# A change to a kernel

A Trainium2 kernel in raw Bass. Each change is traced through the code before it is run; then its result is given, and at the end why.

## The inputs

The reference program's inputs, by name, type and shape:

~~~text
x: float32 [32, 128, 128]
ctx_1024: float32 [32, 77, 128]
mask_Bx1xSxS2_ff1: float32 [32, 1, 128, 77]
L0_attn_Wq: float32 [128, 128]
L0_attn_Wk: float32 [128, 128]
L0_attn_Wv: float32 [128, 128]
L0_attn_Wo: float32 [128, 128]
L0_attn_gn_weight: float32 [128]
L0_attn_gn_bias: float32 [128]
L0_xattn_wq_w: float32 [128, 128]
L0_xattn_wq_b: float32 [128]
L0_xattn_wk_w: float32 [128, 128]
L0_xattn_wk_b: float32 [128]
L0_xattn_wv_w: float32 [128, 128]
L0_xattn_wv_b: float32 [128]
L0_xattn_wo_w: float32 [128, 128]
L0_xattn_wo_b: float32 [128]
L0_ffn_ln1_g: float32 [128]
L0_ffn_ln1_b: float32 [128]
L0_ffn_attn_w: float32 [128, 128]
L0_ffn_ln2_g: float32 [128]
L0_ffn_ln2_b: float32 [128]
L0_ffn_gate_w: float32 [8, 128]
L0_ffn_gate_proj: float32 [8, 512, 128]
L0_ffn_up_proj: float32 [8, 512, 128]
L0_ffn_down_proj: float32 [8, 128, 512]
L1_attn_W_write: float32 [128, 128]
L1_attn_W_read: float32 [128, 128]
L1_attn_decay: float32 []
L1_attn_log_alpha: float32 []
L1_xattn_Wq: float32 [128, 128]
L1_xattn_Wk: float32 [128, 128]
L1_xattn_Wv: float32 [128, 128]
L1_xattn_Wp: float32 [128, 128]
L1_xattn_bp: float32 [128]
L1_xattn_lq1: float32 [4]
L1_xattn_lk1: float32 [4]
L1_xattn_lq2: float32 [4]
L1_xattn_lk2: float32 [4]
L1_xattn_subln_w: float32 [8]
L1_ffn_Wg: float32 [8, 128]
L1_ffn_W1: float32 [8, 256, 128]
L1_ffn_W2: float32 [8, 128, 256]
L1_ffn_W3: float32 [8, 256, 128]
~~~

## The kernel

This version passes the check below. Parts that the changes do not touch are left out, as marked.

~~~python
import math
from contextlib import ExitStack
import concourse.bass as bass
import numpy as np
from concourse import mybir
F32 = mybir.dt.float32
ALU = mybir.AluOpType
ACT = mybir.ActivationFunctionType
AX = mybir.AxisListType
RMAX = bass.bass_isa.ReduceOp.max
P = 128
class Engines:
    ORDER = ("sync", "tensor", "vector", "scalar", "gpsimd")
    def __init__(self, nc, ctx):
        self.nc, self.ctx = nc, ctx
        self.queue = {e: [] for e in self.ORDER}
        self.progress, self.count, self.last = {}, {}, {}
    def sem(self, name):
        return self.ctx.enter_context(self.nc.semaphore(name))
    def stage(self, name):
        for e in self.ORDER[1:]:
            self.progress[e] = self.sem(f"{name}_{e}_done")
            self.count[e] = 0
    def do(self, engine, what, *waits, tell=True):
        step = [[w for w in waits if w is not None], what, None, 1]
        self.queue[engine].append(step)
        if not tell:
            return None
        self.count[engine] += 1
        step[2] = self.progress[engine]
        token = (self.progress[engine], self.count[engine])
        self.last[engine] = token
        return token
    def dma(self, engine, name, out, in_, *waits, **how):
        s = self.sem(f"{name}_landed")
        self.queue[engine].append([[w for w in waits if w is not None],
                                   lambda e: e.dma_start(out, in_, **how), s, 16])
        return (s, 16)
    def wait(self, engine, *waits):
        self.queue[engine].append([[w for w in waits if w is not None], None, None, 0])
    def join(self):
        ends = dict(self.last)
        for e in self.ORDER:
            self.wait(e, *[t for f, t in ends.items() if f != e])
    def emit(self, block):
        def body(name):
            def run(eng):
                seen = {}
                for waits, what, s, by in self.queue[name]:
                    for ws, value in waits:
                        if seen.get(id(ws), 0) < value:
                            eng.wait_ge(ws, value)
                            seen[id(ws)] = value
                    if what is not None:
                        ins = what(eng)
                        if s is not None:
                            ins.then_inc(s, by)
# ... lines 58 to 62 left out
def build(nc, D, out):
    NB, S, C = D["x_tok"].shape[1], D["x_T"].shape[2], D["x_T"].shape[0]
    SK = D["ctx_T"].shape[2]
    GB = 4
    NG = NB // GB
    GN = GB * S
    EPS = 1e-5
    NE0, I0 = D["gate_T"].shape[1], D["gate_T"].shape[2]
    NE1, I1 = D["w1_T"].shape[1], D["w1_T"].shape[2]
    CAP = NB * S // NE1
    NEG = 1e9
    with ExitStack() as ctx:
        def sb(name, shape, dt=F32, scope=ctx):
            return scope.enter_context(nc.sbuf_tensor(name, shape, dt))
        E = Engines(nc, ctx)
        do = E.do
        ps = ctx.enter_context(nc.psum_tensor("ps", [P, 8, 512], F32))
# ... lines 80 to 88 left out
        gates = sb("gates_sb", [P, 2, 8])
# ... lines 90 to 97 left out
        minus_half = sb("minus_half", [P, P])
        EW = max(2 * NE0 * I0 + NE0 * I0, 2 * NE1 * I1 + NE1 * I1)
        expert_w = sb("expert_w", [P, EW])
        PJ = {n: i for i, n in enumerate(PROJ)}
        CO = {n: i for i, n in enumerate(COLS)}
        W = lambda n: proj[:, PJ[n], :]
# ... lines 104 to 136 left out
        t_half = do("gpsimd", lambda e: e.memset(minus_half[:, :], -0.5))
        t_pad = do("gpsimd", lambda e: e.memset(x_Tp[:, 0:8], 0.0))
        def keep_busy(bank, times, *waits, n=512):
            for _ in range(times):
                do("tensor", lambda e: e.matmul(ps[:, bank, 0:n], filler[:, 0:P], filler[:, 0:n],
                                                start=True, stop=True), t_filler, *waits, tell=False)
        def group(G):
            return slice(G * GB, (G + 1) * GB)
        def layer_stats(G, ready):
            t = ready
            for b in range(G * GB, (G + 1) * GB):
                t = do("vector", lambda e, b=b: e.bn_stats(stats[:, b, :], x_tok[:, b, :]), ready)
            for b in range(G * GB, (G + 1) * GB):
                t2 = do("vector", lambda e, b=b: e.bn_aggr(mv[:, b, :], stats[:, b, :]), t)
            g = group(G)
            t3 = do("gpsimd", lambda e: e.tensor_scalar(veps[:, g], mv[:, g, 1], EPS, None, ALU.add), t2)
            return do("gpsimd", lambda e: e.tensor_tensor(rstd[:, g], veps[:, g], minus_half[:, 0:GB], ALU.pow),
                      t3, t_half)
        def residual(G, summand, ready, times=1.0):
            g = group(G)
            t = do("vector", lambda e: e.scalar_tensor_tensor(x_tok[:, g, :], x_tok[:, g, :], times, summand,
                                                              ALU.mult, ALU.add), ready, l_xtok)
            return t, layer_stats(G, t)
        def normalize(G, ready, dst=None, *waits):
            dst = x_tok if dst is None else dst
            for i, b in enumerate(range(G * GB, (G + 1) * GB)):
                o = dst[:, b, :] if dst is x_tok else dst[:, i, :]
                t = do("vector", lambda e, b=b, o=o: e.tensor_scalar(
                    o, x_tok[:, b, :], mv[:, b, 0:1], rstd[:, b:b + 1], ALU.subtract, ALU.mult), ready, *waits)
            return t
        def turn(src, bank, *waits):
            for i in range(GB):
                t = do("tensor", lambda e, i=i, tile=src(i): e.transpose(ps[:, bank, i * S:(i + 1) * S], tile, ident),
                       *waits, l_mats, tell=i == GB - 1)
            return t
        def bank4(bank):
            return ps[:, bank, :].rearrange("p (b c) -> p b c", b=GB)
        def renew_xT(G, ready, bank, bank_free):
            t = turn(lambda i: x_tok[:, G * GB + i, :], bank, ready, bank_free)
            return do("scalar", lambda e: e.copy(x_T[:, group(G), :], bank4(bank)), t)
        def output():
            for G in range(NG):
                stores.append(E.dma("sync", f"out{G}", out[:, group(G), :], x_tok[:, group(G), :], x_done[G]))
        stores = []
        rows_d = nc.dram_tensor("choice_rows", (NB * S, C), F32, kind="Internal").ap()
        sums_d = nc.dram_tensor("choice_sums", (NB * S, C), F32, kind="Internal").ap()
# ... lines 183 to 186 left out
        NH, HD = 8, C // 8
# ... lines 188 to 201 left out
        group_used = [None] * (NG + 1)
        def ret_project(G, which):
            nonlocal free7
            s = G % 2
# ... lines 206 to 260 left out
        def ret_turn(G):
            for b in range(G * GB, (G + 1) * GB):
                t3 = do("vector", lambda e, b=b: e.bn_stats(ystat[:, b, :], yT[:, b, :]), y_copied[G])
            return t3
# ... lines 265 to 268 left out
        for u in range(n_u + 2):
            if u < n_u:
                ret_scores(u)
            if u % 8 in (1, 2, 3) and u // 8 + 1 < NG:
                ret_project(u // 8 + 1, u % 8 - 1)
            if u >= 1 and u - 1 < n_u:
                ret_values(u - 1)
            if u % 8 == 4 and u >= 8:
                ret_turn(u // 8 - 1)
        t = ret_turn(NG - 1)
        for b in range(NB):
            t2 = do("vector", lambda e, b=b: e.bn_aggr(ymv[:, b, :], ystat[:, b, :]), t)
        mean_h, delta, dvar, v_h, y_scale, y_bias, tmp = [small[:, i, :] for i in range(7)]
        t3 = do("tensor", lambda e: e.matmul(ps[:, 6, 0:NB], headavg, ymv[:, :, 0], start=True, stop=True), t2)
        t4 = do("vector", lambda e: e.tensor_copy(mean_h, ps[:, 6, 0:NB]), t3)
        t5 = do("vector", lambda e: e.tensor_tensor(delta, ymv[:, :, 0], mean_h, ALU.subtract), t4)
        t6 = do("vector", lambda e: e.tensor_tensor(dvar, delta, delta, ALU.mult), t5)
        t7 = do("vector", lambda e: e.tensor_tensor(dvar, dvar, ymv[:, :, 1], ALU.add), t6)
        t8 = do("tensor", lambda e: e.matmul(ps[:, 6, 0:NB], headavg, dvar, start=True, stop=True), t7)
        t9 = do("vector", lambda e: e.tensor_scalar(v_h, ps[:, 6, 0:NB], EPS, None, ALU.add), t8)
        t10 = do("gpsimd", lambda e: e.tensor_tensor(tmp, v_h, minus_half[:, 0:NB], ALU.pow), t9, t_half)
        t11 = do("vector", lambda e: e.tensor_scalar(y_scale, tmp, col("gn_w"), None, ALU.mult), t10, l_cols)
        t12 = do("vector", lambda e: e.tensor_tensor(delta, mean_h, y_scale, ALU.mult), t11)
        t13 = do("vector", lambda e: e.tensor_scalar(y_bias, delta, -1.0, col("gn_b"), ALU.mult, ALU.add), t12)
        bank_free = [None] * 8
        pend = [None] * NG
        affine = [None] * NG
        def ret_affine(G):
            for b in range(G * GB, (G + 1) * GB):
                affine[G] = do("scalar", lambda e, b=b: e.activation(
                    yT[:, b, :], yT[:, b, :], ACT.Identity, scale=y_scale[:, b:b + 1],
                    bias=y_bias[:, b:b + 1]), t13)
        ret_affine(0)
        for G in range(NG + 2):
# ... lines 303 to 318 left out
        def cross_attention(name, differential):
            scope = ExitStack()
            E.stage(name)
            NA = 2 if differential else 1
            NK = 4 * NA
            UH = 8
            VD = 8
            ND, NPB = 4, 6
# ... lines 327 to 353 left out
            NW = 2 * NB
            Q_FACTOR = 1.0 / (NEG * math.sqrt(8.0))
            FILL = 3
# ... lines 357 to 361 left out
            def before(tokens, i):
                return tokens[i] if i >= 0 else None
            def project(G, which):
# ... lines 365 to 367 left out
                if which == 0:
                    t = do("tensor", lambda e: e.matmul(ps[:, 7, :], W(name + "_q"), x_T[:, group(G), :],
                                                        start=True, stop=True), free7)
                    if differential:
                        free7 = do("scalar", lambda e: e.mul(qT[:, s, :], ps[:, 7, :], 0.5), t, old)
                    else:
                        free7 = do("scalar", lambda e: e.activation(
                            qT[:, s, :], ps[:, 7, :], ACT.Identity, scale=Q_FACTOR, bias=qbias[:, 0:1]),
                            t, old, t_qbias)
                elif which == 1:
                    kin = ctx_T[:, group(G), :]
                    kp = ps[:, 7, 0:GB * SK]
                    t = do("tensor", lambda e: e.matmul(kp, W(name + "_k"), kin, start=True, stop=True),
                           free7, l_ctx)
                    src = kp.rearrange("p (b k) -> p b k", b=GB)
                    for j in range(NK):
                        dst = kB[:, s, j, :, :]
                        pick = picks[:, (6 if differential else 2) + j:(7 if differential else 3) + j]
                        if differential:
                            free7 = do("scalar", lambda e, dst=dst, pick=pick: e.activation(
                                dst, src, ACT.Copy, scale=pick), t, old)
                        else:
                            bias = kbias[:, j:j + 1]
                            free7 = do("scalar", lambda e, dst=dst, pick=pick, bias=bias: e.activation(
                                dst, src, ACT.Identity, scale=pick, bias=bias), t, old, t_kbias)
                else:
                    for i in range(GB):
                        t = do("tensor", lambda e, i=i: e.matmul(
# ... lines 396 to 398 left out
                    for i in range(GB):
                        flat = vX[:, s, i, :, :, :].rearrange("p g j c -> p g (j c)")
                        dst = bass.AP(tensor=flat.tensor, offset=flat.offset,
                                      ap=[list(flat.ap[0]), [128, 4], [40, 4], [1, VD]])
                        src = ps[0:SK, 7, i * C:(i + 1) * C].rearrange("p (g j d) -> p g j d", g=4, d=VD)
                        free7 = do("scalar", lambda e, dst=dst, src=src: e.copy(dst, src), t, old, t_zero)
                ready[G][which] = free7
            def score_products(u):
                w, att = divmod(u, NA)
                b, half = divmod(w, 2)
                G, i = divmod(b, GB)
                s = G % 2
                bp = 2 * (u % 2)
                keep_busy(bp, FILL, qk_free[u % 2])
                for q in range(2):
                    g = 2 * half + q
                    t = do("tensor", lambda e, g=g, q=q: e.matmul(
                        ps[:, bp + q, 0:4 * SK].rearrange("p (j k) -> p j k", j=4),
                        qT[32 * g:32 * g + 32, s, i * S:(i + 1) * S],
                        kB[32 * g:32 * g + 32, s, 4 * att:4 * att + 4, i, :], start=True, stop=True),
                        qk_free[u % 2], *ready[G], tell=q == 1)
                scored[u] = t
                if half == 1 and i == GB - 1:
                    qk_last[G] = t
# ... lines 423 to 448 left out
            def exponentials(u):
                exp_done[u] = do("scalar", lambda e: e.activation(
                    pS[:, u % NPB, :, :], dS[:, u % ND, :, :], ACT.Exp, scale=1.0 if differential else -NEG),
                    soft[u], before(p_used, u - NPB))
# ... lines 453 to 477 left out
            def turn_p(w):
                nonlocal pt_free
                for h in range(UH):
                    t = do("tensor", lambda e, h=h: e.transpose(
                        ps[0:SK, 4 + h // 4, (h % 4) * S:(h % 4 + 1) * S], nS[:, w % 3, h, :], ident),
                        n_done[w], pt_free, tell=h == UH - 1)
                turned[w] = t
                pt_free = pt_ready[w] = do("scalar", lambda e: e.copy(
                    pT[:, w % 2, :, :].rearrange("p (g h) q -> p g (h q)", g=2), ps[0:SK, 4:6, :]),
                    t, before(av_done, w - 2))
# ... lines 488 to 516 left out
            def rms(G):
                nonlocal free7
                s = G % 2
                t = do("tensor", lambda e: e.matmul(ps[:, 7, :], mean8, sq[:, s, :], start=True, stop=False),
                       c_done[G], free7, tell=False)
                for i in range(GB):
                    t = do("tensor", lambda e, i=i: e.matmul(
                        ps[:, 7, i * S:(i + 1) * S], lsq[:, s, i, :], ident, start=False, stop=i == GB - 1),
                        lsq_done[G], tell=i == GB - 1)
                free7 = t = do("scalar", lambda e: e.activation(rr[:, s, :], ps[:, 7, :], ACT.Ln), t, cN_used[s])
                rms_done[G] = do("scalar", lambda e: e.activation(rr[:, s, :], rr[:, s, :], ACT.Exp, scale=-0.5), t)
            rms_done = [None] * NG
            def scaled_context(G):
                s = G % 2
                c_done[G] = do("vector", lambda e: e.scalar_tensor_tensor(
                    cN[:, s, :], cT[:, s, :], sub_w[:, 0:1], rr[:, s, :], ALU.mult, ALU.mult), rms_done[G], t_sub, cN_used[s])
            def context_out(G):
                nonlocal free7
                s = G % 2
                src = cN if differential else cT
                for i in range(GB):
                    t = do("tensor", lambda e, i=i: e.matmul(
                        ps[:, 7, i * C:(i + 1) * C], src[:, s, i * S:(i + 1) * S], W(name + "_o"),
                        start=True, stop=True), c_done[G], free7, tell=i == GB - 1)
                cT_used[s] = cN_used[s] = out_done[G] = t
            def output_bias(G):
                b = rows[:, (1 if differential else 0):(2 if differential else 1), :].broadcast_to([P, GB, C])
                g = group(G)
                biased[G] = do("gpsimd", lambda e: e.tensor_tensor(x_tok[:, g, :], x_tok[:, g, :], b, ALU.add),
                               x_done[G], l_rows)
            def add_up(G):
                nonlocal free7
                E.wait("vector", biased[G])
                free7, pend[G] = residual(G, bank4(7), out_done[G])
            out_done, biased = [None] * NG, [None] * NG
            def finish(G):
                x_done[G] = normalize(G, pend[G])
            def renew(G):
                nonlocal free7
                free7 = xT_done[G] = renew_xT(G, x_done[G], 7, free7)
                if differential:
                    for what, to, done in (("rows", rows_d, row_store), ("sums", sums_d, sum_store)):
                        done.append(E.dma("sync", f"x1_{what}{G}", to[G * GN:(G + 1) * GN, :].rearrange(
                            "(b t) c -> t b c", b=GB), x_tok[:, group(G), :], x_done[G]))
# ... lines 561 to 588 left out
            OUT = 7 if differential else 6
            LN, LT, LV = (1 if differential else 2), 3, 4
# ... lines 591 to 630 left out
        def moe_top2():
            scope = ExitStack()
            E.stage("moe")
            NT = 2 * NB + NE0
            NX = 4
            rows_d = nc.dram_tensor("moe_rows", (NB * S, C), F32, kind="Internal").ap()
            y_d = nc.dram_tensor("moe_y", (2 * NB * S, C), F32, kind="Internal").ap()
# ... lines 638 to 646 left out
            h_done, tT_used, n2_used = [None] * NG, [None] * 2, [None] * 3
            def stats_of(src, G, ready, *waits):
                for i in range(GB):
                    t = do("vector", lambda e, i=i, tile=src(i): e.bn_stats(stats[:, G * GB + i, :], tile), ready, *waits)
                for i in range(GB):
                    t2 = do("vector", lambda e, i=i: e.bn_aggr(mv[:, G * GB + i, :], stats[:, G * GB + i, :]), t)
                g = group(G)
                t3 = do("gpsimd", lambda e: e.tensor_scalar(veps[:, g], mv[:, g, 1], EPS, None, ALU.add), t2)
                return do("gpsimd", lambda e: e.tensor_tensor(rstd[:, g], veps[:, g], minus_half[:, 0:GB],
                                                              ALU.pow), t3, t_half)
            def normal(dst, src, G, ready, *waits):
                for i in range(GB):
                    b = G * GB + i
                    t = do("vector", lambda e, b=b, to=dst(i), tile=src(i): e.tensor_scalar(
                        to, tile, mv[:, b, 0:1], rstd[:, b:b + 1], ALU.subtract, ALU.mult), ready, *waits)
                return t
            turned1, turned2, n_done = [None] * NG, [None] * NG, [None] * NG
            def norm1(G):
                s = G % 2
                n_done[G] = normal(lambda i: n1[:, s, i, :], lambda i: x_tok[:, G * GB + i, :], G, l1_done[G],
                                   n1_used[s])
            def turn1(G):
                s = G % 2
                n1_used[s] = t = turn(lambda i: n1[:, s, i, :], s, n_done[G], free[s])
                free[s] = turned1[G] = do("scalar", lambda e: e.activation(
                    nT[:, s, :, :], bank4(s), ACT.Identity, scale=col("ln1_g"), bias=col("ln1_b")), t, nT_used[s])
            def product1(G):
                s = G % 2
                for i in range(GB):
                    t4 = do("tensor", lambda e, i=i: e.matmul(ps[:, 2 + s, i * C:(i + 1) * C], nT[:, s, i, :],
                                                              W("attn_w"), start=True, stop=True),
                            turned1[G], free[2 + s], tell=i == GB - 1)
                nT_used[s] = t4
            def sum1(G):
                s = G % 2
                g = group(G)
                t4 = nT_used[s]
                h_done[G] = t5 = do("vector", lambda e: e.tensor_tensor(
                    hB[:, G % 3, :, :], bank4(2 + s), x_tok[:, g, :], ALU.add), t4)
                free[2 + s] = xh_done[G] = do("vector", lambda e: e.scalar_tensor_tensor(
                    x_tok[:, g, :], x_tok[:, g, :], 2.0, bank4(2 + s), ALU.mult, ALU.add), t5)
                l2_done[G] = stats_of(lambda i: hB[:, G % 3, i, :], G, h_done[G])
            def norm2(G):
                n_done[G] = t = normal(lambda i: n2[:, G % 3, i, :], lambda i: hB[:, G % 3, i, :], G, l2_done[G],
                                       row_store[G - 3] if G >= 3 else None, turned2[G - 3] if G >= 3 else None)
                row_store[G] = E.dma("sync", f"rows{G}", rows_d[G * GN:(G + 1) * GN, :].rearrange(
                    "(b t) c -> t b c", b=GB), n2[:, G % 3, :, :], t)
            def turn2(G):
                s = G % 2
                t = turned2[G] = turn(lambda i: n2[:, G % 3, i, :], 4 + s, n_done[G], free[4 + s])
                free[4 + s] = tT_ready[s] = do("scalar", lambda e: e.activation(
                    tT[:, s, :], ps[:, 4 + s, :], ACT.Identity, scale=col("ln2_g"), bias=col("ln2_b")), t, tT_used[s])
            def logits_of(G):
                s = G % 2
                for i in range(GB):
                    t = do("tensor", lambda e, i=i: e.matmul(
                        ps[:, 6, (G * GB + i) * 8:(G * GB + i) * 8 + 8], tT[:, s, i * S:(i + 1) * S],
                        gates[:, 0, :], start=True, stop=True), tT_ready[s], l_gates, tell=i == GB - 1)
                tT_used[s] = t
                return t
# ... lines 707 to 733 left out
            lo = sb("rt_lo", [P, 2, NB], scope=r_scope)
            tl = sb("rt_tiles", [P, 6, NE0], scope=r_scope)
            cmp32 = sb("rt_cmp", [P, NE0, NB], scope=r_scope)
            cmpT = sb("rt_cmpT", [1, NT, NE0], scope=r_scope)
            exp_f = sb("rt_exp_f", [1, NT], scope=r_scope)
            hotL = sb("rt_hotL", [P, 8, P], mybir.dt.float16, scope=r_scope)
            hotH = sb("rt_hotH", [P, 8, NT], mybir.dt.float16, scope=r_scope)
            inv = sb("rt_inv", [P, 6, NT], scope=r_scope)
            v = lambda f, *w: do("vector", f, *w)
            B3 = [P, NB, NE0]
            eio = iotas[:, 0:NE0].unsqueeze(1).broadcast_to(B3)
            over_e = lambda x: x.unsqueeze(2).broadcast_to(B3)
            over_b = lambda x: x.unsqueeze(1).broadcast_to(B3)
            flat = lambda x: x.rearrange("p b e -> p (b e)")
            logits, oh1, oh2, rest = lg[:, :, :], wk[:, 0, :, :], wk[:, 1, :, :], wk[:, 2, :, :]
            tmp0, tmp1, scanA, scanB = wk[:, 3, :, :], wk[:, 4, :, :], wk[:, 5, :, :], wk[:, 6, :, :]
            a = v(lambda e: e.tensor_copy(lg[:, :, :], ps[:, 6, 0:NB * 8].rearrange("p (b e) -> p b e", b=NB)), t_logits)
            def first_max(src, onehot, top, a):
                a = v(lambda e: e.tensor_reduce(top, src, AX.X, ALU.max), a)
                a = v(lambda e: e.tensor_tensor(tmp0, src, over_e(top), ALU.is_lt), a)
                a = v(lambda e: e.scalar_tensor_tensor(tmp1, tmp0, 100.0, eio, ALU.mult, ALU.add), a, l_picks)
                a = v(lambda e: e.tensor_reduce(hi[:, 0, :], tmp1, AX.X, ALU.min), a)
                return v(lambda e: e.tensor_tensor(onehot, eio, over_e(hi[:, 0, :]), ALU.is_equal), a)
            a = first_max(logits, oh1, sc[:, 0, :], a)
            a = v(lambda e: e.scalar_tensor_tensor(flat(rest), flat(oh1), -3.0e38, flat(logits), ALU.mult, ALU.add), a)
            a = first_max(rest, oh2, sc[:, 1, :], a)
            a = v(lambda e: e.tensor_tensor(tmp0, oh1, oh2, ALU.add), a)
            tb = do("tensor", lambda e: e.matmul(ps[:, 0, 0:NB * 8], below, flat(tmp0), start=True, stop=True), a)
            tt = do("tensor", lambda e: e.matmul(ps[:, 1, 0:NB * 8], ones, flat(tmp0), start=True, stop=True), a)
            totals = ps[:, 1, 0:NB * 8].rearrange("p (b e) -> p b e", b=NB)
            within = ps[:, 0, 0:NB * 8].rearrange("p (b e) -> p b e", b=NB)
            a = v(lambda e: e.tensor_tensor(lo[:, 0, :], sc[:, 1, :], sc[:, 0, :], ALU.subtract), a)
            ex = do("scalar", lambda e: e.activation(lo[:, 1, :], lo[:, 0, :], ACT.Exp), a)
            a = v(lambda e: e.tensor_copy(scanA, totals), tt)
            src, dst, sh = scanA, scanB, 1
            while sh < NB:
                v(lambda e, s=src, d=dst, sh=sh: e.tensor_copy(d[:, 0:sh, :], s[:, 0:sh, :]), a)
                a = v(lambda e, s=src, d=dst, sh=sh: e.tensor_tensor(
                    d[:, sh:NB, :], s[:, sh:NB, :], s[:, 0:NB - sh, :], ALU.add), a)
                src, dst, sh = dst, src, 2 * sh
            incl = src
            count, ntile, base, base2 = [tl[:, i, :] for i in range(4)]
            a = v(lambda e: e.tensor_scalar(count, incl[:, NB - 1, :], 1.0 / P, None, ALU.mult), a)
            a = v(lambda e: e.tensor_tensor(cmp32[:, :, :], iotas[:, 0:NB].unsqueeze(1).broadcast_to([P, NE0, NB]),
                                            count.unsqueeze(2).broadcast_to([P, NE0, NB]), ALU.is_lt), a)
            a = v(lambda e: e.tensor_reduce(ntile, cmp32[:, :, :], AX.X, ALU.add), a)
            z, y = ntile, base
            bufs, sh = [base, base2], 1
            while sh < NE0:
                d = bufs[0]
                v(lambda e, z=z, d=d, sh=sh: e.tensor_copy(d[:, 0:sh], z[:, 0:sh]), a)
                a = v(lambda e, z=z, d=d, sh=sh: e.tensor_tensor(d[:, sh:NE0], z[:, sh:NE0], z[:, 0:NE0 - sh],
                                                                 ALU.add), a)
                z, bufs, sh = d, bufs[::-1], 2 * sh
            end = z
            a = v(lambda e: e.tensor_tensor(
# ... lines 790 to 806 left out
            a = v(lambda e: e.tensor_scalar(weight[:, 0, :], lo[:, 1, :], 1.0, None, ALU.add), a, ex)
            a = v(lambda e: e.reciprocal(weight[:, 0, :], weight[:, 0, :]), a)
            t_w = v(lambda e: e.tensor_tensor(weight[:, 1, :], weight[:, 0, :], lo[:, 1, :], ALU.mult), a)
            a = v(lambda e: e.tensor_copy(hi[:, :, :], slot_i[:, :, :]), t_w)
# ... lines 811 to 813 left out
            HB = NB // 2
            hot_used = [None] * 8
            n = 0
            for k in range(2):
                for b in range(NB):
                    i = n % 8
                    tl_ = v(lambda e, i=i, k=k, b=b: e.tensor_scalar(
                        hotL[:, i, :], iota16[:, 0:P], lo[:, k, b:b + 1], None, ALU.is_equal), a, hot_used[i], t_i16)
                    th_ = v(lambda e, i=i, k=k, b=b: e.tensor_scalar(
                        hotH[:, i, :], iota16[:, 0:NT], hi[:, k, b:b + 1], tokens[:, b % HB:b % HB + 1],
                        ALU.is_equal, ALU.mult), a, hot_used[i])
                    r = 2 * k + b // HB
                    hot_used[i] = t = do("tensor", lambda e, i=i, r=r, b=b: e.matmul(
                        ps[:, 2, r * NT:(r + 1) * NT], hotL[:, i, :], hotH[:, i, :],
                        start=b % HB == 0, stop=b % HB == HB - 1), th_)
                    n += 1
            q = lambda i: inv[:, i, :]
            part = lambda r: ps[:, 2, r * NT:(r + 1) * NT]
            a = v(lambda e: e.tensor_copy(q(0), part(1)), t)
            a = v(lambda e: e.tensor_tensor(q(1), q(0), part(3), ALU.add), a)
            b_ = v(lambda e: e.tensor_copy(q(2), part(2)), a)
# ... lines 835 to 854 left out
            KC = I0 // P
# ... lines 856 to 861 left out
            def before(tokens, i):
                return tokens[i] if i >= 0 else None
            gather_sem = [E.sem(f"gathered{i}") for i in range(NX)]
            scatter_sem = [E.sem(f"scattered{i}") for i in range(NX)]
            def gather(j):
                i = j % NX
                E.queue["gpsimd"].append([
                    [w for w in (t_src, before(xg_used, j - NX), *(row_store if j == 0 else ())) if w],
                    lambda e: e.indirect_dma_start(
                        out=xg[:, i, :], out_offset=None, in_=rows_d,
                        in_offset=bass.IndirectOffsetOnAxis(ap=src_i[:, j:j + 1], axis=0)),
                    gather_sem[i], 16])
                got[j] = (gather_sem[i], 16 * (j // NX + 1))
            def tile_turn(j):
                i = j % NX
                xg_used[j] = t = do("tensor", lambda e: e.transpose(ps[:, 6, 0:P], xg[:, i, :], ident),
                                    got[j], bfree[6])
                bfree[6] = xT_ready[j] = do("scalar", lambda e: e.activation(
                    xgT[:, i, :], ps[:, 6, 0:P], ACT.Identity, scale=col("ln2_g"), bias=col("ln2_b")),
                    t, before(xT_used, j - NX))
            def tile_offset(j):
                def load(e):
                    at[j] = e.value_load(exp_i[0:1, j:j + 1], min_val=0, max_val=(NE0 - 1) * I0)
                E.queue["tensor"].append([[t_exp], load, None, 0])
            def tile_gate_up(j):
                bg, bu = (0, 1) if j % 2 == 0 else (2, 3)
                i = j % NX
                tg = do("tensor", lambda e: e.matmul(ps[:, bg, :], xgT[:, i, :], gate_f[:, bass.ds(at[j], I0)],
                                                     start=True, stop=True), xT_ready[j], bfree[bg])
                xT_used[j] = tu = do("tensor", lambda e: e.matmul(
                    ps[:, bu, :], xgT[:, i, :], up_f[:, bass.ds(at[j], I0)], start=True, stop=True), bfree[bu])
                bfree[bg] = t = do("scalar", lambda e: e.activation(gS[:, j % 2, :], ps[:, bg, :], ACT.Silu),
                                   tg, before(h_ready, j - 2))
                bfree[bu] = h_ready[j] = do("vector", lambda e: e.tensor_tensor(
                    hS[:, j % 2, :], gS[:, j % 2, :], ps[:, bu, :], ALU.mult), t, tu, before(hT_used, j - 2))
            def tile_turn_h(j):
                for k in range(KC):
                    t = do("tensor", lambda e, k=k: e.transpose(
                        ps[:, 4 + j % 2, k * P:(k + 1) * P], hS[:, j % 2, k * P:(k + 1) * P], ident),
                        h_ready[j], bfree[4 + j % 2], tell=k == KC - 1)
                hT_used[j] = t
                bfree[4 + j % 2] = hT_ready[j] = do("scalar", lambda e: e.copy(hT[:, j % 2, :], ps[:, 4 + j % 2, :]),
                                                    t, before(yready, j - 2))
# ... lines 905 to 919 left out
            for l in l_moe0:
                E.wait("tensor", l)
            for j in range(3):
                gather(j)
            tile_turn(0)
            tile_offset(0)
            for j in range(NT + 2):
# ... lines 927 to 936 left out
                if j + 3 < NT:
                    gather(j + 3)
            E.wait("sync", *stored[-NX:])
            y2 = sb("moe_y2", [P, 3, 2, GB, C], scope=scope)
            fin = [None] * NG
# ... lines 942 to 1022 left out
        def expert_choice(w1, w3, w2, l_moe1):
            scope = ExitStack()
            E.stage("choice")
            JR = P // NE1
            TW = NB * S // JR
            BJ = TW // S
            K = 26
            TILES = CAP // P
            LO, HI = 32, CAP // 32
            FAR = 3.0e38
# ... lines 1033 to 1133 left out
            HB = NB // 2
            EH = 4
# ... lines 1136 to 1159 left out
            A, B_, C_, D_ = [inv[:, i, :, :].rearrange("p q i -> p (q i)") for i in range(4)]
# ... lines 1161 to 1173 left out
            t = pe(lambda e: e.matmul(ps[:, 4, 8:8 + NE1], ones, per_e[:, :], start=True, stop=True), a)
            t_rsum = v(lambda e: e.reciprocal(rsum[:, :], ps[:, 4, 8:8 + NE1]), t)
            E.join()
            r_scope.close()
            NC = I1 // P
            NXG, NY = 4, 2
            xg = sb("ch_x", [P, NXG, TILES, C], scope=scope)
            xgT = sb("ch_xT", [P, NE1, CAP], scope=scope)
            gS = sb("ch_g", [P, 2, NC, CAP], scope=scope)
            hS = sb("ch_h", [P, 2, NC, CAP], scope=scope)
            yS = sb("ch_y", [P, NY, TILES, C], scope=scope)
            wS = sb("ch_w", [P, NE1, TILES], scope=scope)
            bfree = [None] * 8
            got, xT_ready, xT_read, h_ready, h_used, g_used = [[None] * NE1 for _ in range(6)]
            logit = [None] * NE1
            gather_sem = [E.sem(f"choice_gathered{i}") for i in range(NXG)]
            scatter_sem = E.sem("choice_scattered")
            all_tiles = 16 * TILES
            def before(tokens, i):
                return tokens[i] if i >= 0 else None
            def gather(x):
                for i in range(TILES):
                    n = x * TILES + i
                    E.queue["gpsimd"].append([
                        [w for w in (t_idx, before(xT_read, x - NXG), *(row_store if x == 0 else ())) if w],
                        lambda e, n=n, i=i: e.indirect_dma_start(
                            out=xg[:, x % NXG, i, :], out_offset=None, in_=rows_d,
                            in_offset=bass.IndirectOffsetOnAxis(ap=idx_i[:, n:n + 1], axis=0)),
                        gather_sem[x % NXG], 16])
                got[x] = (gather_sem[x % NXG], all_tiles * (x // NXG + 1))
            def turn_x(x):
                for i in range(TILES):
                    t = pe(lambda e, i=i: e.transpose(ps[:, 4, i * P:(i + 1) * P], xg[:, x % NXG, i, :], ident),
                           got[x], bfree[4])
                xT_read[x] = t
                bfree[4] = xT_ready[x] = do("scalar", lambda e: e.copy(xgT[:, x, :], ps[:, 4, :]), t)
            def slot_scores(x):
                for i in range(TILES):
                    n = (x * TILES + i) * NE1
                    t = pe(lambda e, i=i, n=n: e.matmul(ps[:, 5, n:n + NE1], xgT[:, x, i * P:(i + 1) * P],
                                                        gates[:, 1, :], start=True, stop=True), xT_ready[x])
                logit[x] = t
            def slot_weights():
                for x in range(NE1):
                    src = ps[:, 5, x * TILES * NE1:(x + 1) * TILES * NE1].rearrange("p (i e) -> p i e", e=NE1)
                    t = do("scalar", lambda e, x=x, src=src: e.activation(
                        wS[:, x, :], src[:, :, x], ACT.Exp, bias=edge[:, x:x + 1]), logit[NE1 - 1])
                return t
            def gate_up(x):
                for c in range(NC):
                    bg, bu = 2 * c, 2 * c + 1
                    tg = pe(lambda e, c=c, bg=bg: e.matmul(ps[:, bg, :], w1[:, x, c * P:(c + 1) * P], xgT[:, x, :],
                                                           start=True, stop=True), xT_ready[x], bfree[bg])
                    tu = pe(lambda e, c=c, bu=bu: e.matmul(ps[:, bu, :], w3[:, x, c * P:(c + 1) * P], xgT[:, x, :],
                                                           start=True, stop=True), bfree[bu])
                    bfree[bg] = ts = do("scalar", lambda e, c=c, bg=bg: e.activation(
                        gS[:, x % 2, c, :], ps[:, bg, :], ACT.Silu), tg, before(h_ready, x - 2))
                    bfree[bu] = th = v(lambda e, c=c, bu=bu: e.tensor_tensor(
                        hS[:, x % 2, c, :], gS[:, x % 2, c, :], ps[:, bu, :], ALU.mult),
                        ts, tu, before(h_used, x - 2))
                h_ready[x] = th
            def down(x):
                bank = 6 + x % 2
                for i in range(TILES):
                    for c in range(NC):
                        t = pe(lambda e, i=i, c=c: e.matmul(
                            ps[:, bank, i * C:(i + 1) * C], hS[:, x % 2, c, i * P:(i + 1) * P], w2[:, x, c, :],
                            start=c == 0, stop=c == NC - 1), h_ready[x], bfree[bank])
                h_used[x] = t
                for i in range(TILES):
                    t2 = v(lambda e, i=i: e.tensor_scalar(
                        yS[:, x % NY, i, :], ps[:, bank, i * C:(i + 1) * C], wS[:, x, i:i + 1], rsum[:, x:x + 1],
                        ALU.mult, ALU.mult), t, t_weights, (scatter_sem, all_tiles * (x - NY + 1)) if x >= NY else None)
                    n = x * TILES + i
                    E.queue["gpsimd"].append([
                        [t2, *([(scatter_sem, all_tiles * x)] if x else sum_store)],
                        lambda e, n=n, i=i: e.indirect_dma_start(
                            out=sums_d, out_offset=bass.IndirectOffsetOnAxis(ap=idx_i[:, n:n + 1], axis=0),
                            in_=yS[:, x % NY, i, :], in_offset=None, compute_op=ALU.add),
                        scatter_sem, 16])
                bfree[bank] = t2
            for l in l_moe1:
                E.wait("tensor", l)
            for x in range(NXG):
                gather(x)
            for x in range(NE1):
                turn_x(x)
                if x + NXG < NE1:
                    gather(x + NXG)
                slot_scores(x)
            t_weights = slot_weights()
            for x in range(NE1 + 1):
                if x < NE1:
                    gate_up(x)
                if x >= 1:
                    down(x - 1)
            fin = [None] * NG
            done = [(scatter_sem, all_tiles * NE1)]
            for G in range(NG + 1):
                if G < NG:
                    l = E.dma("sync", f"sum{G}", x_tok[:, group(G), :],
                              sums_d[G * GN:(G + 1) * GN, :].rearrange("(b t) c -> t b c", b=GB), *done)
                    fin[G] = layer_stats(G, l)
# ... lines 1277 to 1285 left out
        output()
        E.wait("sync", *stores)
        with nc.Block() as block:
            E.emit(block)
PROJ = ["ret_q", "ret_k", "ret_v", "ret_o", "x0_q", "x0_k", "x0_v", "x0_o", "attn_w",
        "w_write", "w_read", "x1_q", "x1_k", "x1_v", "x1_o"]
COLS = ["gn_w", "gn_b", "xq_b", "xk_b", "ln1_g", "ln1_b", "ln2_g", "ln2_b", "subln_w", "decay", "log_alpha", "xv_b"]
# ... lines 1293 to 1309 left out
def kernel(**inputs):
# ... lines 1311 to 1313 left out
    B, S, C = i["x"].shape
# ... lines 1315 to 1324 left out
    cols = [i["L0_attn_gn_weight"], i["L0_attn_gn_bias"], i["L0_xattn_wq_b"], i["L0_xattn_wk_b"],
            i["L0_ffn_ln1_g"], i["L0_ffn_ln1_b"], i["L0_ffn_ln2_g"], i["L0_ffn_ln2_b"],
            np.tile(i["L1_xattn_subln_w"], 16), rep(i["L1_attn_decay"])[:, 0], rep(i["L1_attn_log_alpha"])[:, 0],
# ... lines 1328 to 1344 left out
    for name, a in data.items():
        a = np.ascontiguousarray(a)
        arrays[name] = a
        D[name] = nc.dram_tensor(name, a.shape, mybir.dt.from_np(a.dtype), kind="ExternalInput").ap()
    out = nc.dram_tensor("out", (S, B, C), F32, kind="ExternalOutput").ap()
# ... lines 1350 to 1353 left out
~~~

## The check

Each version is built for the chip and then run in the instruction-level simulator with its race detector on. The run must end, and the outputs must be finite and agree with the reference within bounds. A version can fail by a data race, a semaphore race, a deadlock, NaN or inf, wrong values, a read of memory that it has not written, or a refusal by the build. The simulator fills memory that was never written with NaN and refuses most reads of bytes that still belong to an earlier tile.

## Change 1, to the kernel above

~~~diff
--- before.py
+++ after.py
@@ -286,7 +286,8 @@
         t7 = do("vector", lambda e: e.tensor_tensor(dvar, dvar, ymv[:, :, 1], ALU.add), t6)
         t8 = do("tensor", lambda e: e.matmul(ps[:, 6, 0:NB], headavg, dvar, start=True, stop=True), t7)
         t9 = do("vector", lambda e: e.tensor_scalar(v_h, ps[:, 6, 0:NB], EPS, None, ALU.add), t8)
-        t10 = do("gpsimd", lambda e: e.tensor_tensor(tmp, v_h, minus_half[:, 0:NB], ALU.pow), t9, t_half)
+        t10 = do("scalar", lambda e: e.activation(tmp, v_h, ACT.Sqrt), t9)
+        t10 = do("vector", lambda e: e.reciprocal(tmp, tmp), t10)
         t11 = do("vector", lambda e: e.tensor_scalar(y_scale, tmp, col("gn_w"), None, ALU.mult), t10, l_cols)
         t12 = do("vector", lambda e: e.tensor_tensor(delta, mean_h, y_scale, ALU.mult), t11)
         t13 = do("vector", lambda e: e.tensor_scalar(y_bias, delta, -1.0, col("gn_b"), ALU.mult, ALU.add), t12)
@@ -383,7 +384,12 @@
                     for j in range(NK):
                         dst = kB[:, s, j, :, :]
                         pick = picks[:, (6 if differential else 2) + j:(7 if differential else 3) + j]
-                        if differential:
+                        if G == 0 and j % 2:
+                            extra = do("vector", lambda e, dst=dst, pick=pick, j=j: e.tensor_scalar(
+                                dst, src, pick, None, ALU.mult) if differential else e.tensor_scalar(
+                                dst, src, pick, kbias[:, j:j + 1], ALU.mult, ALU.add), t, None if differential else t_kbias)
+                            k_extra.append(extra)
+                        elif differential:
                             free7 = do("scalar", lambda e, dst=dst, pick=pick: e.activation(
                                 dst, src, ACT.Copy, scale=pick), t, old)
                         else:
@@ -403,6 +409,11 @@
                         src = ps[0:SK, 7, i * C:(i + 1) * C].rearrange("p (g j d) -> p g j d", g=4, d=VD)
                         free7 = do("scalar", lambda e, dst=dst, src=src: e.copy(dst, src), t, old, t_zero)
                 ready[G][which] = free7
+                if which == 1 and k_extra:
+                    ready[G].append(k_extra.pop())
+                    k_extra.clear()
+                    E.wait("tensor", ready[G][-1])
+            k_extra = []
             def score_products(u):
                 w, att = divmod(u, NA)
                 b, half = divmod(w, 2)
@@ -741,6 +752,10 @@
             inv = sb("rt_inv", [P, 6, NT], scope=r_scope)
             v = lambda f, *w: do("vector", f, *w)
             B3 = [P, NB, NE0]
+            restart = sb("rt_restart", [P, NB * NE0], scope=r_scope)
+            t_restart = do("gpsimd", lambda e: e.memset(restart[:, :], 1.0))
+            t_restart = do("gpsimd", lambda e: e.memset(restart[:, :].rearrange("p (e b) -> p e b", e=NE0)[:, :, 0:1],
+                                                        0.0), t_restart)
             eio = iotas[:, 0:NE0].unsqueeze(1).broadcast_to(B3)
             over_e = lambda x: x.unsqueeze(2).broadcast_to(B3)
             over_b = lambda x: x.unsqueeze(1).broadcast_to(B3)
@@ -764,14 +779,11 @@
             within = ps[:, 0, 0:NB * 8].rearrange("p (b e) -> p b e", b=NB)
             a = v(lambda e: e.tensor_tensor(lo[:, 0, :], sc[:, 1, :], sc[:, 0, :], ALU.subtract), a)
             ex = do("scalar", lambda e: e.activation(lo[:, 1, :], lo[:, 0, :], ACT.Exp), a)
-            a = v(lambda e: e.tensor_copy(scanA, totals), tt)
-            src, dst, sh = scanA, scanB, 1
-            while sh < NB:
-                v(lambda e, s=src, d=dst, sh=sh: e.tensor_copy(d[:, 0:sh, :], s[:, 0:sh, :]), a)
-                a = v(lambda e, s=src, d=dst, sh=sh: e.tensor_tensor(
-                    d[:, sh:NB, :], s[:, sh:NB, :], s[:, 0:NB - sh, :], ALU.add), a)
-                src, dst, sh = dst, src, 2 * sh
-            incl = src
+            by_e = lambda i: wk[:, i, :, :].rearrange("p b e -> p (b e)")
+            a = v(lambda e: e.tensor_copy(by_e(5).rearrange("p (e b) -> p e b", e=NE0),
+                                          totals.rearrange("p b e -> p e b")), tt)
+            a = v(lambda e: e.tensor_tensor_scan(by_e(6), restart[:, :], by_e(5), 0.0, ALU.mult, ALU.add), a, t_restart)
+            incl = by_e(6).rearrange("p (e b) -> p b e", e=NE0)
             count, ntile, base, base2 = [tl[:, i, :] for i in range(4)]
             a = v(lambda e: e.tensor_scalar(count, incl[:, NB - 1, :], 1.0 / P, None, ALU.mult), a)
             a = v(lambda e: e.tensor_tensor(cmp32[:, :, :], iotas[:, 0:NB].unsqueeze(1).broadcast_to([P, NE0, NB]),
@@ -819,13 +831,13 @@
                     i = n % 8
                     tl_ = v(lambda e, i=i, k=k, b=b: e.tensor_scalar(
                         hotL[:, i, :], iota16[:, 0:P], lo[:, k, b:b + 1], None, ALU.is_equal), a, hot_used[i], t_i16)
-                    th_ = v(lambda e, i=i, k=k, b=b: e.tensor_scalar(
+                    th_ = do("gpsimd" if n % 4 == 3 else "vector", lambda e, i=i, k=k, b=b: e.tensor_scalar(
                         hotH[:, i, :], iota16[:, 0:NT], hi[:, k, b:b + 1], tokens[:, b % HB:b % HB + 1],
                         ALU.is_equal, ALU.mult), a, hot_used[i])
                     r = 2 * k + b // HB
                     hot_used[i] = t = do("tensor", lambda e, i=i, r=r, b=b: e.matmul(
                         ps[:, 2, r * NT:(r + 1) * NT], hotL[:, i, :], hotH[:, i, :],
-                        start=b % HB == 0, stop=b % HB == HB - 1), th_)
+                        start=b % HB == 0, stop=b % HB == HB - 1), th_, tl_)
                     n += 1
             q = lambda i: inv[:, i, :]
             part = lambda r: ps[:, 2, r * NT:(r + 1) * NT]
@@ -1185,7 +1197,7 @@
             wS = sb("ch_w", [P, NE1, TILES], scope=scope)
             bfree = [None] * 8
             got, xT_ready, xT_read, h_ready, h_used, g_used = [[None] * NE1 for _ in range(6)]
-            logit = [None] * NE1
+            weighted = [None] * NE1
             gather_sem = [E.sem(f"choice_gathered{i}") for i in range(NXG)]
             scatter_sem = E.sem("choice_scattered")
             all_tiles = 16 * TILES
@@ -1211,14 +1223,10 @@
                 for i in range(TILES):
                     n = (x * TILES + i) * NE1
                     t = pe(lambda e, i=i, n=n: e.matmul(ps[:, 5, n:n + NE1], xgT[:, x, i * P:(i + 1) * P],
-                                                        gates[:, 1, :], start=True, stop=True), xT_ready[x])
-                logit[x] = t
-            def slot_weights():
-                for x in range(NE1):
-                    src = ps[:, 5, x * TILES * NE1:(x + 1) * TILES * NE1].rearrange("p (i e) -> p i e", e=NE1)
-                    t = do("scalar", lambda e, x=x, src=src: e.activation(
-                        wS[:, x, :], src[:, :, x], ACT.Exp, bias=edge[:, x:x + 1]), logit[NE1 - 1])
-                return t
+                                                        gates[:, 1, :], start=True, stop=True), xT_ready[x], bfree[5])
+                src = ps[:, 5, x * TILES * NE1:(x + 1) * TILES * NE1].rearrange("p (i e) -> p i e", e=NE1)
+                bfree[5] = weighted[x] = do("scalar", lambda e: e.activation(
+                    wS[:, x, :], src[:, :, x], ACT.Exp, bias=edge[:, x:x + 1]), t)
             def gate_up(x):
                 for c in range(NC):
                     bg, bu = 2 * c, 2 * c + 1
@@ -1243,7 +1251,7 @@
                 for i in range(TILES):
                     t2 = v(lambda e, i=i: e.tensor_scalar(
                         yS[:, x % NY, i, :], ps[:, bank, i * C:(i + 1) * C], wS[:, x, i:i + 1], rsum[:, x:x + 1],
-                        ALU.mult, ALU.mult), t, t_weights, (scatter_sem, all_tiles * (x - NY + 1)) if x >= NY else None)
+                        ALU.mult, ALU.mult), t, weighted[x], (scatter_sem, all_tiles * (x - NY + 1)) if x >= NY else None)
                     n = x * TILES + i
                     E.queue["gpsimd"].append([
                         [t2, *([(scatter_sem, all_tiles * x)] if x else sum_store)],
@@ -1254,19 +1262,17 @@
                 bfree[bank] = t2
             for l in l_moe1:
                 E.wait("tensor", l)
-            for x in range(NXG):
+            for x in range(NXG - 1):
                 gather(x)
-            for x in range(NE1):
-                turn_x(x)
-                if x + NXG < NE1:
-                    gather(x + NXG)
-                slot_scores(x)
-            t_weights = slot_weights()
             for x in range(NE1 + 1):
                 if x < NE1:
+                    turn_x(x)
+                    slot_scores(x)
                     gate_up(x)
                 if x >= 1:
                     down(x - 1)
+                if x + NXG - 1 < NE1:
+                    gather(x + NXG - 1)
             fin = [None] * NG
             done = [(scatter_sem, all_tiles * NE1)]
             for G in range(NG + 1):
~~~

### Trace

**Step 1. Hunks, in the diff's order.**
- `t10`: GpSimd `pow` becomes ScalarE Sqrt plus VectorE reciprocal on `tmp`.
- `project`, which 1, `G == 0`, odd `j`: VectorE reads PSUM bank 7 and writes `kB`, with tokens in `k_extra`.
- After `ready[G][which] = free7`: the last extra joins `ready[G]`, and TensorE waits for it.
- `restart`: new tile in `r_scope`, with two GpSimd memsets.
- Prefix sum: a doubling loop becomes one scan over `wk` 5 and 6.
- `hotH`: every fourth build moves to GpSimd, and the matmul also waits `tl_`.
- `expert_choice`: `slot_scores` computes `wS` per expert through bank 5; `weighted[x]` replaces `t_weights`; turn, score, gate/up, down and gather are interleaved.

**Step 2. Square root and reciprocal.** `v_h` is written by `t9`, which Sqrt awaits. The reciprocal awaits Sqrt and works in place, and `t11` awaits the rebound `t10`. Both operands are SBUF. EPS keeps a variance sum away from zero. The Trainium skill's page "ScalarE: Activation LUTs" recommends reciprocal plus Sqrt over the Rsqrt function and warns of a loose sqrt budget, with 58 ULP measured on [1,2). That is about 1e-5 relative at most. The removed `t_half` wait belonged only to `minus_half`, no longer read here. Closed.

**Step 3. VectorE share of the key projection: values and tokens.** Without `differential`, NK = 4, so j = 1, 3 go to VectorE; with it NK = 8, so j = 1, 3, 5, 7. `e.tensor_scalar(dst, src, pick, kbias..., mult, add)` equals Identity with scale and bias. Who orders `picks` for VectorE? The first call waits `t_kbias`. In the differential call `picks` has no new wait, but MoE's `first_max` waited `l_picks` on VectorE, and it belongs to the earlier layer. `t_kbias`'s own producer is partly left out.

The extra omits `old`. `old` is computed in left-out lines; for group 0 no earlier group of this scope has read `kB`. Later, group 2 reuses slot 0 behind its `old`.

After the loop `k_extra.pop()` takes the highest VectorE count, which covers the earlier ones on the same semaphore. `E.wait("tensor", ready[G][-1])` precedes the next bank 7 matmul, so the VectorE reads finish before that write. `score_products` unpacks `*ready[G]`, so all of `kB` is written before use. `k_extra` is bound right after `project`'s definition and before later calls.

**Step 4. Bank 7 read by two engines.** Even `j` on ScalarE and odd `j` on VectorE wait for the same matmul `t`. Nothing orders the two reads of bank 7, same quadrants. The Trainium skill's PSUM page says that on silicon two engines on one bank and quadrant collide, ScalarE read with VectorE read included. This is a real hardware hazard. For the check, the question is whether the simulator's detector reports it. Neither access writes PSUM, so no value depends on the order, and the `kB` destinations differ in `j`. The check names a "PSUM bank conflict" without saying that two reads count. This stays open as the main risk.

**Step 5. `restart`.** The memset to 1.0 covers NB * NE0 = 256 columns (NB = 32 follows from CAP = 512 with NE1 = 8), 1024 bytes. The second memset zeroes columns 0, 32, ..., 224 and waits for the first. The scan waits `t_restart`. Could the first memset hit bytes of an earlier scope still in use? The scope opening is left out; a join there would place its waits ahead of this memset in the GpSimd queue. No printed line shows otherwise.

**Step 6. Scan.** The copy waits `tt` and stores totals as (e b). The recurrence state = state * restart + total resets at each 32nd column, so column e*32+31 holds expert e's total. `incl` views it as p b e, and `incl[:, NB - 1, :]` picks those columns. The old loop ran sh = 1, 2, 4, 8, 16 and ended in `scanB`, which is `wk` 6, the same storage. The scan waits `a`, and `count` waits the scan, so every VectorE read after write keeps a semaphore. Inputs are SBUF, all starting at partition 0. Consumers in the partly left-out lines receive the same logical shape.

**Step 7. `hotH` on GpSimd.** n = 3 gives i = 3; n = 7 gives i = 7; n = 11 gives i = 3 with `hot_used[3]`; n = 63 gives i = 7. The slots stay with one engine, and the matmul waits both `th_` and `tl_`, which matters since `tl_` is no longer implied by `th_` there. GpSimd waits `a`, which covers `hi`. It does not wait `t_i16`: is `iota16` ordered? Its producer is in left-out lines. If it is compute work from before an earlier stage's join, the join and then `a` order it. No printed line shows a late producer. Operands are SBUF, legal for GpSimd.

**Step 8. Slot weights.** TILES = 4. Expert 0 writes bank 5 columns 0 to 31, expert 3 columns 96 to 127, expert 7 columns 224 to 255. Does TensorE write bank 5 while ScalarE reads it? `bfree[5]` is the Exp of x-1, and the matmuls wait it, so no. `start=True` clears bits, not data, and no group is left accumulating. The VectorE product awaits `weighted[x]`. `gate_up` uses the same `bfree` table, so any bank shared with bank 4 or 5 would also be ordered.

**Step 9. Gather slots and deadlock.** Gathers 0 to 2 come first. Iteration 0 adds 3; iteration 1 adds 4, whose `xT_read[0]` exists; iteration 4 adds 7, with `xT_read[3]`; iterations 5 to 8 add none. Turn 3 follows gather 3 by three iterations. Slot semaphores reach 64, then 128, and a second use starts only after the first was consumed.

On the GpSimd queue, gather 4 stands behind scatter 0. Scatter 0 needs down(0), which TensorE reaches before turn 2, whose gather is already issued. Gather 7 stands behind scatter 3, needing down(3) in iteration 4, before turn 7. VectorE runs th(x), then the output of down(x-1), the order in which TensorE runs them. No cycle. Scatter waits 64*x are unchanged; `row_store` is waited at the queue's first gather.

**Step 10. Weighing.** Waits removed with the old blocks have replacements, and slot and semaphore counts agree. The riskiest new access is the VectorE read of bank 7 beside ScalarE's. `E.wait("tensor", ready[G][-1])` closes it against the next write, while the read-read overlap remains a possible data race report. Since both only read, the forecast is a pass, with that overlap the leading alternative.

Verdict before the run: it passes the check (chance of passing: 60 in 100).

### Result

The version failed with a data race.

~~~text
PsumBankConflict: PSUM bank conflict (core 0): DVE READ(ps) and the earlier Activation READ(ps) both use PSUM bank 7, partitions 0-31, and nothing orders them: the earlier instruction is Activation instruction #107 and engine DVE is only synchronized with Activation instructions through #106.
Prior Instruction I-14307 : ACT Activation wait:S[x0_vector_done]>=2 out=[dt.float32@x0_kB_set:[[2464, 128], [1, 308]]] in=[dt.float32@ps_set+3584:[[4096, 128], [1, 308]], dt.float32@x0_kbias_set:[[4, 128], [1, 1]], dt.float32@picks_sb_set+2:[[193, 128], [1, 1]], 0] func=ActivationFunctionType.Identity  update:S[x0_scalar_done]++1
Current Instruction I-10222 : DVE TensorScalarPtr wait:S[x0_vector_done]>=2 out=[dt.float32@x0_kB_set+308:[[2464, 128], [1, 308]]] in=[dt.float32@ps_set+3584:[[4096, 128], [1, 308]], dt.float32@picks_sb_set+3:[[193, 128], [1, 1]], dt.float32@x0_kbias_set+1:[[4, 128], [1, 1]]] op0=AluOpType.mult reverse0=False op1=AluOpType.add reverse1=False apply_transpose=False is_tensor_scalar_addr=False is_scalar_tensor_tensor=False is_tensor_tensor_scan=False negate_second_output=False  update:S[x0_vector_done]++1
~~~

## Trying a fix

Step 4 found it: Activation #107 (`x0_kB_set` offset 0, j = 0) and DVE TensorScalarPtr (offset 308, j = 1) both read bank 7, DVE synchronized only through #106. A repair must chain alternating readers. Step 7's gap, GpSimd `hotH` without `t_i16`, is likely another missing order.

~~~diff
--- before.py
+++ after.py
@@ -390,10 +390,11 @@
                                 dst, src, pick, kbias[:, j:j + 1], ALU.mult, ALU.add), t, None if differential else t_kbias)
                             k_extra.append(extra)
+                            t = extra
                         elif differential:
-                            free7 = do("scalar", lambda e, dst=dst, pick=pick: e.activation(
+                            free7 = t = do("scalar", lambda e, dst=dst, pick=pick: e.activation(
                                 dst, src, ACT.Copy, scale=pick), t, old)
                         else:
                             bias = kbias[:, j:j + 1]
-                            free7 = do("scalar", lambda e, dst=dst, pick=pick, bias=bias: e.activation(
+                            free7 = t = do("scalar", lambda e, dst=dst, pick=pick, bias=bias: e.activation(
                                 dst, src, ACT.Identity, scale=pick, bias=bias), t, old, t_kbias)
                 else:
@@ -834,5 +835,5 @@
                     th_ = do("gpsimd" if n % 4 == 3 else "vector", lambda e, i=i, k=k, b=b: e.tensor_scalar(
                         hotH[:, i, :], iota16[:, 0:NT], hi[:, k, b:b + 1], tokens[:, b % HB:b % HB + 1],
-                        ALU.is_equal, ALU.mult), a, hot_used[i])
+                        ALU.is_equal, ALU.mult), a, hot_used[i], t_i16)
                     r = 2 * k + b // HB
                     hot_used[i] = t = do("tensor", lambda e, i=i, r=r, b=b: e.matmul(
~~~

Each bank 7 read now waits for the read before it, so ScalarE and VectorE alternate in order, and the next TensorE write still waits for the last extra. Every token comes from a step queued earlier, so no cycle arises, and no count or space changes. The added `t_i16` wait is equally acyclic. What remains is a hidden fault in the scan's consumers, the `restart` bytes or the reordered expert loop, none of which the first run is known to have reached. Chance of passing: 77 in 100.

The patched version passed the check.

The run confirms that chaining the key-projection reads cures the fault, though it was not run on a chip. The chain gives up their overlap and adds more order than needed: after group 0, ScalarE waits for its own last read. "Each bank 7 read now waits for the read before it" holds only in the `which == 1` loop. "A repair must chain alternating readers" is too strong: one engine could make all its reads first, with one wait before the other engine's reads. The `t_i16` wait guesses at left-out lines, was not tested alone and is unproven.

## Why change 1 failed

The Trainium skill's PSUM page decides it: two engines on one bank and quadrant conflict, two reads included. Before the change only ScalarE's FIFO queue read `src`, so the reads could not meet. A chip would be harmed if the reads overlap, which is likely as both start on the same matmul: that page measured `PSUM_COLLISION` and mostly wrong data for ScalarE and VectorE reads.

The trace in hindsight. Step 4 found the pair: "Nothing orders the two reads of bank 7, same quadrants", and cited the page. It then left the matter open on "Neither access writes PSUM, so no value depends on the order", and step 10 turned that into a pass with "Since both only read".

The same PSUM page says colliding readers mostly get wrong data, so step 4's "no value depends on the order" is false on a chip. Step 4 also says that the check names a "PSUM bank conflict"; the check as printed names a data race but no bank conflict, and the run counted this conflict of two reads as a data race. The wait lists `t, None if differential else t_kbias` and `t, old, t_kbias` name no token that orders one engine's read after the other's, so the hazard was visible before the run.

Step 3's bank 7 argument is right as far as it goes, but it concerns only the later write. The patched version's pass showed no second fault. Step 7's question about `t_i16` stays open, since the patched version added that wait together with the chain.

To carry over. When a change lets two engines access one PSUM bank in the same quadrant, look for a token that orders one engine's access after the other's; sharing the producer's token is not enough, even if both only read.
